# A change to a kernel

A Trainium2 kernel in Tile. Each change is traced through the code before it is run; then its result is given, and at the end why.

## The inputs

From the reference program:

~~~python
kernel_name = 'mk_gnn_preln_d1_gnn_r8_1a4c0d'
_drawn_inputs = setup_inputs
def setup_inputs(seed: int=0):
    np.random.seed(seed)
    _w = jnp.asarray
    def _rec_inputs():
        import jax
        import jax.numpy as jnp
        _gk = jax.random.key(seed)
        x = -0.0005121 + 1.001 * jax.random.normal(jax.random.fold_in(_gk, 1), (6250, 64), jnp.float32)
        _s = jax.random.randint(jax.random.fold_in(_gk, 2), (100000,), 0, 6250, jnp.int32)
        _d = jax.random.randint(jax.random.fold_in(_gk, 3), (100000,), 0, 6250, jnp.int32)
        _loop = jnp.arange(6250, dtype=jnp.int32)
        src = jnp.concatenate([_s, _d, _loop])
        dst = jnp.concatenate([_d, _s, _loop])
        _o = jnp.argsort(dst, stable=True)
        src = src[_o]
        dst = dst[_o]
        edge_attr_64 = -8.16379e-05 + 0.999858 * jax.random.normal(jax.random.fold_in(_gk, 12), (206250, 64), jnp.float32)
        return (x, src, dst, edge_attr_64)
    x, src, dst, edge_attr_64 = _rec_inputs()
    def _L0_gnn_setup():
        import jax, jax.numpy as jnp
        import numpy as np
        N_NODES = 6250
        N_EDGES = 200000
        HID = 64
        key = jax.random.key(seed)
        ks = jax.random.split(key, 8)
        node_feat = jax.random.normal(ks[0], (N_NODES, HID), dtype=jnp.float32)
        edge_feat = jax.random.normal(ks[1], (N_EDGES, HID), dtype=jnp.float32)
        src = jax.random.randint(ks[2], (N_EDGES,), 0, N_NODES, dtype=jnp.int32)
        dst = jax.random.randint(ks[3], (N_EDGES,), 0, N_NODES, dtype=jnp.int32)
        s1 = 1.0 / np.sqrt(HID)
        s2 = 1.0 / np.sqrt(2 * HID)
        W1 = jax.random.uniform(ks[4], (HID, 2 * HID), jnp.float32, -s1, s1)
        b1 = jax.random.uniform(ks[5], (2 * HID,), jnp.float32, -s1, s1)
        W2 = jax.random.uniform(ks[6], (2 * HID, HID), jnp.float32, -s2, s2)
        b2 = jax.random.uniform(ks[7], (HID,), jnp.float32, -s2, s2)
        return {'node_feat': node_feat, 'edge_feat': edge_feat, 'src': src, 'dst': dst, 'W1': W1, 'b1': b1, 'W2': W2, 'b2': b2}
    _L0_gnn_all = _L0_gnn_setup()
    _L0_gnn_in = {k: v for k, v in _L0_gnn_all.items() if k in ('W1', 'b1', 'W2', 'b2')}
    del _L0_gnn_all
    return {'x': x, 'src': src, 'dst': dst, 'edge_attr_64': edge_attr_64, 'L0_gnn_W1': _L0_gnn_in['W1'], 'L0_gnn_b1': _L0_gnn_in['b1'], 'L0_gnn_W2': _L0_gnn_in['W2'], 'L0_gnn_b2': _L0_gnn_in['b2']}
def setup_inputs(seed=0):
    import zlib
    import numpy as np
    out = dict(_drawn_inputs(seed))
    spreads = {}
    factors = {'L0_gnn_b1': 7.07, 'L0_gnn_b2': 3.761}
    for name, (base, spread) in spreads.items():
        noise = np.random.default_rng([zlib.crc32(name.encode()), seed]).standard_normal(out[name].shape)
        drawn = base * np.exp(spread * noise) if base else spread * noise
        out[name] = jnp.asarray(drawn.astype(out[name].dtype))
    for name, factor in factors.items():
        out[name] = (out[name] * factor).astype(out[name].dtype)
    return out
~~~

## The kernel

This version passes the check below. Parts that the changes do not touch are left out, as marked.

~~~python
import struct
from contextlib import ExitStack
import concourse.bass as bass
import concourse.tile as tile
from concourse import mybir
from concourse.bass import ds
from concourse.masks import make_identity
from concourse._compat import with_exitstack
F32 = mybir.dt.float32
BF16 = mybir.dt.bfloat16
I32 = mybir.dt.int32
I16 = mybir.dt.int16
# ... lines 13 to 16 left out
OP = mybir.AluOpType
AX = mybir.AxisListType
PSUM = bass.MemoryType.PSUM
P = 128
N = 6250
E = 206250
D = 64
HID = 128
EPS = 1e-5
NP = 126
J = 8
G = -(-E // (P * J))
# ... lines 29 to 39 left out
QP = 32
# ... lines 41 to 44 left out
GP = 20
GA = G - GP
EA = GA * P * J
JL = 4
assert (E - (G - 1) * P * J) <= P * JL and J % JL == 0
HI = 49
LO_BITS = 7
DST_BITS = 13
V = 3
SLOTS = 127
NX = 14
BT = 84
BN = V * BT
NW = 23
SB = 6
ST = 6
STEPS = BT // ST
FRESH = 8
# ... lines 63 to 77 stand in the diff
LAST_CHUNKS = ((4, 4), (8, 8))
HOT_AT = (3, 6, 10)
LAST_HOT_AT = (2, 5)
TAKE = 0
PLACE = 3
GROUPS = (1, 3)
LAST_GROUPS = (1, 5)
LAYERS = {11: 2}
LAST_LAYERS = {1: 2, 4: 2, 7: 2}
BY_VECTOR = 24
BTL = 56
PAIR = 2 * ST
WPC = 64
# ... lines 91 to 95 left out
FAR = 16383
# ... lines 97 to 100 left out
NT = -(-NC // RC)
L1 = 256
NR = GN * P * J // L1 // P
Q1 = 64
QA = Q1 + P
assert Q1 % 32 == 0 and Q1 + 96 <= GA < QA
DUMP = N + 2
A8 = 8
WS = 4
WL = 2
WE = 4
MARK = 0x4300
DIGIT_BITS = 0x4200
ONE = 0x3c
TOP = 0x60
HOTS = 3
ROWS = 2
EB = 36
HT = 18
R = 7 * EB
assert EB % HT == 0 and HT % ST == 0 and 32 * WS == P and 32 * WL >= HI and STEPS % 2 == 0 and FRESH % 2 == 0
# ... lines 122 to 127 left out
NEED_P = N - 31 * GP - 6
OPENING_US = 25.0
QUIET_GATHERS = 8
def four_bytes(byte):
    return struct.unpack("<f", bytes([byte] * 4))[0]
@with_exitstack
def gnn_kernel(ctx: ExitStack, tc: tile.TileContext, x, src_t, dst_t, dst_g, edge, w1, b1, w2, b2, out):
# ... lines 135 to 140 left out
    assert max(pairs) == NP and 2 * sum(pairs) == N
    def nodes(b):
        return start[b + 1] - start[b]
    def columns_of_block(b):
        return BN if b < NW - 1 else BTL * V
    def block_of(n):
        b = min(n // STEPS, NW - 1)
        return b, n - b * STEPS
    consts = ctx.enter_context(tc.tile_pool(name="consts", bufs=1))
    dram = ctx.enter_context(tc.tile_pool(name="dram", bufs=1, space=bass.MemoryType.DRAM))
    ps = ctx.enter_context(tc.tile_pool(name="ps", bufs=2, space=PSUM))
    work = ctx.enter_context(tc.tile_pool(name="work", bufs=2))
    small = ctx.enter_context(tc.tile_pool(name="small", bufs=1))
    table = dram.tile([HI * P, D], F32, name="table")
    packed = dram.tile([QA * P * J, 1], I32, name="packed")
    packed_1 = dram.tile([(Q1 + 1) * P * J, 1], I32, name="packed_1")
    agg = consts.tile([P, ACOLS], F32, name="sums")
    kq = consts.tile([P, 2, R, 2, 2], BF16, name="kq")
# ... lines 159 to 164 stand in the diff
    pr = pools[0].__enter__()
    order = tc.manual_schedule()
    order.__enter__()
# ... lines 168 to 173 stand in the diff
    nc.sync.dma_start(dstn[:Q1 + 1, 0], dst_rows[:Q1 + 1])
    firstp_i = pr.tile([1, GP + GA % 2], I32, name="firstp_i")
    nc.scalar.dma_start(firstp_i.rearrange("o (q h k) -> o q h k", h=2, k=1),
# ... lines 177 to 183 stand in the diff
        queue.dma_start(xl[:, h0:h1, :], x[h0 * P:h1 * P, :].rearrange("(h l) d -> l h d", l=P))
    nc.sync.dma_start(xl[:N % P, HI - 1, :], x[N - N % P:, :])
    load_x(0, nc.sync)
    load_x(1, nc.sync)
    zero = small.tile([P, 1], F32, name="zero")
    nc.vector.memset(zero, 0.0)
    starts = small.tile([1, NT * RC], F32, name="starts")
    nc.vector.memset(starts, 0.0)
    ones = consts.tile([P, P], F32, name="ones")
    nc.vector.memset(ones, 1.0)
    onesb = small.tile([P, P], BF16, name="onesb")
    nc.vector.memset(onesb, 1.0)
    minus = pr.tile([P, P], BF16, name="minus")
# ... lines 197 to 203 stand in the diff
                             bias=float(FAR << DST_BITS))
    parts = [(0, Q1), (Q1, GA)]
    srcf = src.bitcast(F32)
    pts = {}
    def src_turn(k):
        a, z = parts[k]
        nc.scalar.activation(srcf[:, a * J:z * J], src[:, a * J:z * J], AF.Copy)
        pts[k] = ps.tile([P, J, P], F32, tag="pc", name="psrc")
        for j in range(J):
            nc.tensor.transpose(pts[k][:z - a, j, :], srcf.rearrange("p (g j) -> p g j", j=J)[:, a:z, j], ident)
    HW = V * P
# ... lines 215 to 223 left out
    shift = consts.tile([P, 2 * P], F32, name="shift")
# ... lines 225 to 227 left out
    iota = consts.tile([P, WR], F32, name="iota")
    nc.gpsimd.iota(iota, pattern=[[1, WR]], base=0, channel_multiplier=0,
                   allow_small_or_imprecise_dtypes=True)
    iota_a = consts.tile([P, A8], BF16, name="iota_a")
    nc.gpsimd.iota(iota_a, pattern=[[4, A8]], base=P, channel_multiplier=0,
                   allow_small_or_imprecise_dtypes=True)
    iota_w = consts.tile([P, WE], BF16, name="iota_w")
# ... lines 235 to 237 left out
    for k, of in enumerate((1.0 - W, 0.5, WQ - 0.5)):
        nc.gpsimd.memset(edge_w[:, k:k + 1], of)
    needed = small.tile([1, GP], F32, name="needed")
    nc.gpsimd.iota(needed, pattern=[[31, GP]], base=NEED_P, channel_multiplier=0,
# ... lines 242 to 244 left out
    begins_i = pr.tile([P, NC], I32, name="begins_i")
# ... lines 246 to 254 left out
    select = consts.tile([P, W], F32, name="select")
    nc.gpsimd.memset(select, 1.0)
    for q in range(JQ):
        part = select[q * QP:(q + 1) * QP, :]
        nc.gpsimd.affine_select(part, part, pattern=[[1, W]], compare_op=OP.is_equal, fill=0.0, base=-QS[q],
                                channel_multiplier=-1)
        nc.gpsimd.affine_select(part, part, pattern=[[0, W]], compare_op=OP.is_ge, fill=0.0, base=WQ - 1,
# ... lines 262 to 265 left out
    squares_at, rows_at = 0, HI * D
    junk_at = rows_at + 8 * L1
    stat_at = rows_at + 11 * L1
    assert stat_at + 4 * HI + IC <= ACOLS and junk_at + L1 // 2 <= stat_at
# ... lines 270 to 272 left out
    nc.vector.tensor_tensor(from_hw, firsts.unsqueeze(2).to_broadcast([P, NR, IC + 1]),
                            iota_hw.unsqueeze(1).to_broadcast([P, NR, IC + 1]), op=OP.is_ge)
# ... lines 275 to 279 left out
    nc.vector.tensor_tensor(in_hw, from_hw[:, :, :IC], from_hw[:, :, 1:], op=OP.subtract)
    less = pr.tile([P, NR, P], BF16, tag="less", name="less")
    nc.vector.tensor_tensor(less, rest.unsqueeze(2).to_broadcast([P, NR, P]),
                            iota_v.unsqueeze(1).to_broadcast([P, NR, P]), op=OP.is_lt)
# ... lines 284 to 291 left out
    row_i = agg[:, stat_at + 4 * HI:stat_at + 4 * HI + IC].bitcast(I32)
# ... lines 293 to 302 left out
    identb = consts.tile([P, P], BF16, name="identb")
# ... lines 304 to 308 left out
    nc.gpsimd.memset(limit[:, :4], float(Q1 * P * J))
    nc.gpsimd.memset(limit[:, 4:], float(EA))
    first = small.tile([P, IC, 2], F32, name="first")
    first_i = small.tile([P, IC], I32, name="first_i")
    rows_of = {}
    def fetch_row(i):
        at = rows_at + i % 7 * L1 if i < 14 else rows_at + 7 * L1
        rows_of[i] = agg[:, at:at + L1].bitcast(I32)
        gather(rows_of[i], dst_g.rearrange("q h (r k) -> (q h r) k", k=L1), row_i[:, i:i + 1])
    def seek(i0, n):
        for i in range(i0, i0 + n):
            nc.scalar.activation(agg[:, junk_at:junk_at + L1 // 2].bitcast(BF16), rows_of[i], AF.Sign,
                                 bias=nhalf[:, i:i + 1], accum_out=first[:, i, 1:2])
# ... lines 322 to 326 left out
    rel = consts.tile([P, NT * RC, JQ, JP], BF16, name="rel")
    dst_p = consts.tile([P, GP, J], I32, name="dst_p")
    rel_p = dst_p.bitcast(F32)
    base_i = consts.tile([1, GP], I32, name="base_i")
    row2 = small.tile([P, GP], F32, name="row2")
    starts_i = small.tile([1, NC], I32, name="starts_i")
    cols = small.tile([P, NT + 1], F32, name="cols")
    cols_i = small.tile([P, NT], I32, name="cols_i")
    known = {}
    def chunk_starts(c0, c1, tag="po", bufs=1):
# ... lines 337 to 341 left out
        known["s", c0] = px
    def chunk_rows(c0, c1):
        px = known.pop(("s", c0))
        s = starts[:, c0:c1]
        nc.vector.tensor_scalar(s, px[:1, :c1 - c0], float(G * P * J - CE), None, op0=OP.min)
        nc.vector.tensor_copy(starts_i[:, c0:c1], s)
    def chunk_quarters(t0, t1):
# ... lines 349 to 351 left out
        nc.vector.tensor_tensor(quarters, starts[:, t0 * RC:t1 * RC].unsqueeze(2).to_broadcast([1, n, JQ]),
                                row_e.unsqueeze(1).to_broadcast([1, n, JQ]), op=OP.add)
        known["q", t0] = quarters
    def chunk_column(px, t, of):
        nc.tensor.matmul(px[:, t:t + 1], of.rearrange("o c q -> o (c q)"), ones[0:1, 0:1], start=True, stop=True)
    def chunk_columns(t0, t1):
        if ("t", t0) not in known:
            known["t", t0] = ps.tile([P, NT + 1], F32, tag="po", name="pcols", bufs=1)
        quarters = known.pop(("q", t0))
        for t in range(t0, t1):
            chunk_column(known["t", t0], t, quarters[:, (t - t0) * RC:(t - t0 + 1) * RC, :])
    def chunk_numbers():
        known["t", 0] = ps.tile([P, NT + 1], F32, tag="po", name="pcols", bufs=1)
        chunk_column(known["t", 0], NT, row_n)
    def chunk_index(t0, t1):
        px = known.pop(("t", t0))
# ... lines 368 to 371 left out
    pvs = {}
    dsts = {}
    def fetch_dst(t):
        dsts[t] = late.tile([P, CQ], I32, tag="dstq", bufs=2, name="dstq")
        gather(dsts[t], dst_g.rearrange("q h (k o) -> (q h k) o", o=1), cols_i[:, t:t + 1])
    def chunk_nodes(t):
        dst = dsts.pop(t)
        relq = dst.bitcast(F32)
        nc.vector.tensor_scalar(relq, dst, cols[:, NT:], float(CN * RC * t), op0=OP.subtract, op1=OP.subtract)
        nc.vector.scalar_tensor_tensor(relq, iota_q, cols[:, t:t + 1], relq, op0=OP.subtract, op1=OP.max)
        known["n", t] = relq
    def chunk_turn(t):
        relq = known.pop(("n", t)).rearrange("r (p k) -> r k p", k=JP)
        pt = ps.tile([P, JP, P], F32, tag="po", name="pdst", bufs=1)
        for k in range(JP):
            nc.tensor.transpose(pt[:, k, :], relq[:, k, :], ident)
        nc.scalar.activation(rel[:, t * RC:(t + 1) * RC].rearrange("p c q k -> p (c q) k"),
                             pt.rearrange("p k r -> p r k"), AF.Copy)
# ... lines 390 to 399 left out
    def load_chunk(u, k):
# ... lines 401 to 403 left out
        if k == 0:
            first_edges[u] = nc.values_load_multi_w_load_instructions(
                starts_i[0:1, c:c + n], engines=[mybir.EngineType.SP], min_val=0, max_val=G * P * J - CE,
                skip_runtime_bounds_check_because="sums of edges before, at most that by a min")[1]
            feats[u] = {}
        if k < n:
            feats[u][k] = work.tile([P, CT, D], F32, name="feat", bufs=FEATS)
            nc.sync.dma_start(feats[u][k].rearrange("p (q k) d -> p q (k d)", q=JQ),
                              edge[ds(first_edges[u][k], CE), :].rearrange("(q p k) d -> p q (k d)", p=P, k=JP))
    def load(u):
        for k in range(GB):
            load_chunk(u, k)
    hot_of = {}
    by_node = {}
    def chunk_hot(u):
        _, c, n, _ = units[u]
        hot_of[u] = work.tile([P, GB, CT, WQ], F32, tag="hotf", name="hotf")
        nc.vector.tensor_tensor(hot_of[u][:, :n].rearrange("p c j w -> p (c j) w"),
                                rel[:, c:c + n].rearrange("p c q k -> p (c q k)").unsqueeze(2)
                                .to_broadcast([P, n * CT, WQ]),
                                iota[:, :WQ].unsqueeze(1).to_broadcast([P, n * CT, WQ]), op=OP.is_equal)
    def chunk_sum(u, c):
        _, _, n, i = units[u]
        at = (i * GB + c) * D
        for k in range(JP):
            for q in range(JQ):
                j = q * JP + k
                nc.tensor.matmul(bank[q * QP:q * QP + WQ, at:at + D], hot_of[u][:, c, j, :], feats[u][c][:, j, :],
# ... lines 432 to 434 left out
    def take_sums(b):
        n = sum(units[u][2] for u in of_block[b]) * D
# ... lines 437 to 444 left out
    def ring_from(b):
        return min(c for _, _, c in ring_runs(b, 0, columns_of_block(b)))
    def at_columns(b, a, z):
        return [(u, v, c - ring_from(b)) for u, v, c in ring_runs(b, a, z)]
    def chunk_place(u):
        b, c, n, i = units[u]
        for k in range(n):
            o = (c + k) * CN - start[b]
            at = (i * GB + k) * D
            for a, z, to in at_columns(b, o, o + CN):
                nc.tensor.matmul(pvs[b][k * D:(k + 1) * D, to:to + z - a], by_node[b][:, at:at + D],
                                 select[:, a - o:z - o], start=False, stop=False)
    def tiles_of(g):
        return J if g < G - 1 else JL
    to_add = []
    done_at = [0] * G
    def add_sums():
        for g, pa in to_add:
            done_at[g] = max(made)
            to = agg[:, ds(bases.pop(g), W)]
# ... lines 465 to 467 left out
    def group_hot(g):
        n = tiles_of(g)
        hot_g[g] = spare["hotp"][g % GB]
        nc.vector.tensor_tensor(hot_g[g][:, :n], rel_p[:, g - GA, :n].unsqueeze(2).to_broadcast([P, n, W]),
                                iota[:, :W].unsqueeze(1).to_broadcast([P, n, W]), op=OP.is_equal)
    def sum_group(g, tiles):
        b = g % GB
        pa = bank[:, 512 - GB * W:].rearrange("p (b w) -> p b w", b=GB)[:, b, :]
        hot = hot_g.pop(g)
        n = tiles_of(g)
        for j in range(n):
            k = j % 2 * D
            nc.tensor.matmul(pa[k:k + D, :], tiles[:, j, :], hot[:, j, :], start=(j < 2), stop=(j >= n - 2))
        sum_p = spare["sum_p"][:, b, :]
        nc.scalar.activation(sum_p, pa, AF.Copy)
        to_add.append((g, sum_p))
    def read_bases(g, n):
        got = nc.values_load_multi_w_load_instructions(
            base_i[0:1, g - GA:g - GA + n], engines=[mybir.EngineType.DVE], min_val=0, max_val=N - 1,
            skip_runtime_bounds_check_because="clamped to 0 .. N - 1 where base_i is written")[1]
        bases.update({g + i: got[i] for i in range(n)})
    xh = xl
    stat = agg[:, stat_at:stat_at + 4 * HI].rearrange("p (k h) -> p k h", k=4)
    mean, var, rs, rt = (stat[:, k, :] for k in range(4))
    squares = {}
    def wide(a, h0, h1):
        return a[:, h0:h1].unsqueeze(2).to_broadcast([P, h1 - h0, D])
    def norm_mean(k):
        h0, h1 = thirds[k]
        nc.vector.tensor_reduce(mean[:, h0:h1], xh[:, h0:h1], AX.X, OP.add)
    def norm_center(k):
        h0, h1 = thirds[k]
        nc.vector.scalar_tensor_tensor(xh[:, h0:h1], wide(mean, h0, h1), -1.0 / D, xh[:, h0:h1], op0=OP.mult, op1=OP.add)
        part = agg[:, squares_at + h0 * D:squares_at + h1 * D].rearrange("p (h d) -> p h d", d=D)
        nc.scalar.activation(part, xh[:, h0:h1], AF.Square)
        squares[k] = part
    def norm_var(k):
        h0, h1 = thirds[k]
        nc.vector.tensor_reduce(var[:, h0:h1], squares.pop(k), AX.X, OP.add)
    def norm_root():
        nc.vector.tensor_scalar(var, var, 1.0 / D, EPS, op0=OP.mult, op1=OP.add)
        nc.scalar.activation(rt, var, AF.Sqrt)
    def norm_scale():
        nc.vector.reciprocal(rs, rt)
        nc.vector.tensor_tensor(rt, rs, rs, op=OP.mult)
        nc.vector.tensor_tensor(rt, rt, var, op=OP.mult)
        nc.vector.tensor_scalar(rt, rt, -0.5, 1.5, op0=OP.mult, op1=OP.add)
        nc.vector.tensor_tensor(rs, rs, rt, op=OP.mult)
    def norm_h(k):
        h0, h1 = thirds[k]
        nc.vector.scalar_tensor_tensor(xh[:, h0:h1], xh[:, h0:h1], 0.0, wide(rs, h0, h1), op0=OP.max, op1=OP.mult)
        nc.sync.dma_start(table.rearrange("(l h) d -> l h d", l=P)[:, h0:h1, :], xh[:, h0:h1])
    uppers = {}
    def split_upper(k):
        h0, h1 = thirds[k]
# ... lines 523 to 533 stand in the diff
        pool[0] += CLEAR_US
        nc.gpsimd.memset(agg[:, a:z], 0.0)
    def fetch_words(i0, n, p, index):
        words_of[i0] = late.tile([P, 2, P], I32, name="words", bufs=2)
        for i in range(n):
            gather(words_of[i0][:p, i, :], packed_1[:, :] if i0 < 4 else packed[:, :], index[i])
# ... lines 540 to 546 stand in the diff
        a, z = parts[k]
        nc.scalar.activation(srcl[:z - a, k], pts[k][:z - a].rearrange("q j p -> q p j"), AF.Copy)
    def src_merge(k):
        n = (Q1 + 1, P)[k]
        nc.vector.scalar_tensor_tensor(dstn[:n, k], dstn[:n, k], DST_BITS, srcl[:n, k].rearrange("q p j -> q (p j)"),
                                       op0=OP.logical_shift_left, op1=OP.bitwise_or)
# ... lines 553 to 562 stand in the diff
    norm_center(0)
    norm_center(1)
# ... lines 565 to 574 stand in the diff
    nc.tensor.matmul(pe, ones[0:1, :], firstp, start=True, stop=True)
    norm_mean(2)
    norm_center(2)
    norm_var(0)
    for i in range(7, 9):
        fetch_row(i)
    norm_var(1)
    seek(2, 2)
    for i in range(9, 11):
        fetch_row(i)
    src_turn(1)
    seek(4, 3)
# ... lines 587 to 609 stand in the diff
        nc.vector.scalar_tensor_tensor(index, index, float(HI), tmp, op0=OP.mult, op1=OP.add)
    def find_groups():
        nc.vector.tensor_scalar(base_i, row2[0:1, :], 0.0, float(N - 1), op0=OP.max, op1=OP.min)
        nc.vector.tensor_tensor(rel_p, dst_p, row2.unsqueeze(2).to_broadcast([P, GP, J]), op=OP.subtract)
    unpacked = {}
    def unpack(i0, n, p, base, checked, code=None):
        words = words_of.pop(i0)[:p, :n]
        to = {}
        low = words.bitcast(I16).rearrange("p i (s o) -> p i s o", o=2)[..., 0]
        node = late.tile([P, 2, P], I32, name="node")[:p, :n]
        near = late.tile([P, 2, P], I16, name="near")[:p, :n]
        other = node.bitcast(I16)
# ... lines 622 to 628 left out
        def offsets():
            nc.vector.tensor_scalar(node, words, DST_BITS, None, op0=OP.logical_shift_right)
            for i in range(n):
                nc.vector.tensor_scalar(near[:, i], node[:, i], base[:, i:i + 1], float(V),
                                        op0=OP.subtract, op1=OP.min)
# ... lines 634 to 661 left out
    def turn_values(i, p):
        code = unpacked.pop(i)
# ... lines 664 to 673 left out
    def key_copies(i, q, cols):
        pk = turned["k", i] if q == 0 else turned.pop(("k", i))
        for a, n, at in in_ring(cols):
            nc.scalar.activation(
                kq[:, q, at:at + n].rearrange("s i k o -> s (i k) o"),
                pk[:, q, a:a + n].rearrange("s i k -> s (i k)").unsqueeze(2).to_broadcast([P, 2 * n, 2]),
                AF.Copy)
    def value_powers(i, cols):
        pw = turned.pop(("v", i))
        for a, n, at in in_ring(cols):
            nc.scalar.activation(
                kv[:, at:at + n].rearrange("s i k o -> s (i k) o"),
                pw[:, a:a + n].rearrange("s i k -> s (i k)").unsqueeze(2).to_broadcast([P, 2 * n, 2]),
                AF.Copy)
    def turn(i, p, cols):
        turn_keys(i, p)
        turn_values(i, p)
        for q in range(2):
            key_copies(i, q, cols)
        value_powers(i, cols)
# ... lines 694 to 697 left out
    def columns(i):
        a, z = i * P, min(i * P + P, NWIN)
        mid = min(max(SX, a), z)
        return [(u - a, v - a, u + o) for u, v, o in ((a, mid, 0), (mid, z, NX)) if u < v]
    second_n = consts.tile([1, NX], I32, name="second_n")
# ... lines 703 to 709 left out
    def second_next():
# ... lines 711 to 714 left out
        flags["next"] = pn
    def second_flags():
        ends, pn = flags["ends"], flags.pop("next")
# ... lines 718 to 720 left out
    def second_ranks():
# ... lines 722 to 724 left out
        for i in range(IC - 1):
            nc.tensor.matmul(prk[:, i + 1:], onesb, flag[:, i:i + 1].to_broadcast([P, IC - 1 - i]),
                             start=False, stop=(i == IC - 2))
        flags["rank"] = prk
    def second_picks():
        flag, ends, prk = flags["flag"], flags["ends"], flags.pop("rank")
        fl = small.tile([P, 4, IC], F32, name="fl")
        rank, one = fl[:, 0, :], fl[:, 1, :]
        of = fl[:, 2:4, :].rearrange("p a i -> p i a")
        nc.vector.tensor_scalar(of[:, :, 0], nfirst, float(V), None, op0=OP.add)
        nc.vector.tensor_scalar(of[:, :, 1], ends[:, :IC], float(SLOTS), float(EA), op0=OP.add, op1=OP.min)
        nc.vector.tensor_scalar(one, nfirst, float(DUMP), None, op0=OP.subtract)
        nc.vector.scalar_tensor_tensor(rank, prk, 1.0, flag, op0=OP.add, op1=OP.mult)
        pick = late.tile([P, IC, NX], F32, tag="part", name="pick")
        nc.vector.tensor_tensor(pick, rank.unsqueeze(2).to_broadcast([P, IC, NX]),
                                iota[:, 1:NX + 1].unsqueeze(1).to_broadcast([P, IC, NX]), op=OP.is_equal)
        flags["pick"], flags["of"], flags["one"] = pick, of, one
    def second_words():
        pick, of, one = flags["pick"], flags["of"], flags["one"]
        pxn = ps.tile([P, 2 + NX], F32, tag="po", name="pxn", bufs=1)
        px, pn = pxn[:, :2], pxn[:, 2:]
        for i in range(IC):
            nc.tensor.matmul(px[:NX, :], pick[:, i, :], of[:, i, :], start=(i == 0), stop=(i == IC - 1))
# ... lines 748 to 750 left out
    def second_found():
        px, pn = flags.pop("found")
        second_i = small.tile([NX, 1], I32, name="second_i")
        nc.vector.tensor_copy(second_i, px[:NX, 1:2])
        nc.vector.tensor_scalar(second_b, px[:NX, 0:1], float(V), None, op0=OP.subtract)
        nc.vector.tensor_scalar(second_n, pn[:1, :], float(DUMP), float(DUMP), op0=OP.add, op1=OP.min)
        flags["i"] = second_i
    def second_fetch():
        pool[0] += WORDS_US / 2
        fetch_words(2 * PC, 1, NX, [flags.pop("i")[:, :]])
# ... lines 761 to 764 left out
    def outside(k):
        over = ps.tile([P, 512], F32, tag="po", name="over", bufs=1)[:, :GP * J]
        nc.scalar.activation(over, rel_p.rearrange("p g j -> p (g j)"), AF.Relu, scale=1.0 if k else -1.0,
                             bias=edge_w[:, 0:1] if k else 0.0, accum_out=bad[:, k:k + 1])
    def inside_rel(n):
        part, k = divmod(n, 2)
        m = NC * CT // RP
        a = rel[:, :NC].rearrange("p c q k -> p (c q k)")[:, part * m:(part + 1) * m]
        over = ps.tile([P, 512], F32, tag="po", name="over", bufs=1)[:, :m]
        nc.scalar.activation(over, a, AF.Sign, scale=-1.0 if k else 1.0, bias=edge_w[:, 1 + k:2 + k],
                             accum_out=bad[:, 2 + n:3 + n])
    def limits():
# ... lines 777 to 783 left out
        known["b"] = pb
    odd_i = small.tile([1, 1], I32, name="odd_i")
    def limits_found():
        pb = known.pop("b")
# ... lines 788 to 797 left out
    def encode(k):
        c, n = k * EB % R, min(EB, TILES - k * EB)
        at = work.tile([P, EB, 2, A8], BF16, name="at", bufs=1)
        of = work.tile([P, EB, 2, WE], BF16, name="of", bufs=1)
        for to, iota_k, m, key in ((at, iota_a, A8, kq[:, 0]), (of, iota_w, WE, kq[:, 1])):
            nc.vector.tensor_tensor(
                to[:, :n].rearrange("s i k (m o) -> s (i k) m o", o=2),
                iota_k.rearrange("s (m o) -> s m o", o=2).unsqueeze(1).to_broadcast([P, 2 * n, m // 2, 2]),
                key[:, c:c + n].rearrange("s i k o -> s (i k) o").unsqueeze(2).to_broadcast([P, 2 * n, m // 2, 2]),
                op=OP.is_equal)
        pairs_of = of[:, :n].rearrange("s i k (m o) -> s (i k) m o", o=2)
        nc.vector.tensor_tensor(pairs_of, pairs_of, kv[:, c:c + n].rearrange("s i k o -> s (i k) o").unsqueeze(2)
                                .to_broadcast([P, 2 * n, WE // 2, 2]), op=OP.mult)
        codes[k] = at, of
    def rows_of_tiles(j):
        if j * HT >= TILES:
            return
        at, of = codes[j * HT // EB]
        o, n = j * HT % EB, min(HT, TILES - j * HT)
        hot = hotb[:, j % HOTS]
        for k, c, m in ((0, 0, WS), (1, WS * A8, WL)):
            nc.vector.tensor_tensor(
                hot[:SLOTS, :n, c:c + m * A8].rearrange("s i (w a) -> s i w a", a=A8),
                at[:SLOTS, o:o + n, k].unsqueeze(2).to_broadcast([SLOTS, n, m, A8]),
                of[:SLOTS, o:o + n, k, :m].unsqueeze(3).to_broadcast([SLOTS, n, m, A8]), op=OP.mult)
        hots[j] = hot.bitcast(F8)
    def count(n):
# ... lines 825 to 827 left out
        for j in range(m):
            hot = hots[(t0 + j) // HT][:, (t0 + j) % HT]
            nc.tensor.matmul(pc[:, j * WPC:j * WPC + HI], hot[:, :P], hot[:, P:P + HI], start=True, stop=True)
        b, s = block_of(n - 1)
        own = HI - (BY_VECTOR if n == NSTEP - 1 else 0)
        of = pc.bitcast(U8).rearrange("p (m h k) -> p h m k", h=WPC, k=4)
        for u, v, c in ring_runs(b, s * SC, s * SC + m * V):
            to = ring[:, :, c:c + v - u].rearrange("p h (m k) -> p h m k", k=V)
            u, v = u // V - s * ST, v // V - s * ST
            cuts = [0, PART[3], own] if s == STEPS - 2 else [0, own]
            for h0, h1 in zip(cuts, cuts[1:]):
                nc.scalar.activation(to[:, h0:h1], of[:, h0:h1, u:v, :V], AF.Copy)
            if own < HI:
                nc.vector.tensor_copy(to[:, own:], of[:, own:HI, u:v, :V])
    def products(b, a, z):
        if a == 0:
# ... lines 844 to 850 stand in the diff
    at = [0]
    def cut(n):
        at[0] += n
        assert at[0] <= HI * D
        return after[:, at[0] - n:at[0]]
    kept = [(b, min(b + XB, NW), b // XB % 2) for b in range(0, NW, XB)] + [(NW, NB, 2)]
    xs = [cut(n * 2 * D)[:NP].rearrange("p (b k d) -> p b k d", b=n, k=2) for n in (XB, XB, NB - NW)]
    hids = [cut(2 * BN)]
    spare["sum_p"] = cut(GB * W).rearrange("p (b w) -> p b w", b=GB)
    spare["by_node"] = cut(BN // CN * D)
    tail = cut(NX * V)
# ... lines 862 to 866 left out
    def add_products(b):
        pv = pvs.pop(b)
# ... lines 869 to 878 left out
    def add_seconds(k):
        n = min(2, NX - k)
        node = nc.values_load_multi_w_load_instructions(
            second_n[0:1, k:k + n], engines=[mybir.EngineType.DVE], min_val=0, max_val=DUMP,
            skip_runtime_bounds_check_because="sums of a node's number and 0, at most DUMP by a min")[1]
# ... lines 884 to 886 left out
    def residual(g):
        b0, b1, slot = kept[g]
        assert all(b in stored for k in range(g) if kept[k][2] == slot for b in range(*kept[k][:2]))
        b = b0
        while b < b1:
            z = b + 1
            while z < b1 and pairs[z] == pairs[b]:
                z += 1
            to = xs[slot][:, b - b0:z - b0]
            if pairs[b] < NP:
# ... lines 897 to 899 left out
    def add_b2(g):
        b0, b1, slot = kept[g]
        n = 2 * (b1 - b0)
        biased.update(range(b0, b1))
        to = xs[slot][:, :b1 - b0].rearrange("p b k d -> p (b k) d")
        nc.vector.tensor_tensor(to, to, b2s.unsqueeze(1).to_broadcast([NP, n, D]), op=OP.add)
# ... lines 906 to 908 left out
    def mlp_hidden(bs, k=0):
# ... lines 910 to 912 left out
        nc.tensor.matmul(ph, w1s, agg[:, a:z], start=True, stop=True)
        outs[bs] = hids[k][:, :z - a]
        nc.scalar.activation(outs[bs], ph, AF.Relu, bias=b1s)
    def mlp_product(bs, k=0):
        hid = outs[bs]
        po = ps.tile([P, 2, 2, D], F32, tag="pc" if k else "po", name="po", bufs=2 if k else 1)
        for i, b in enumerate(bs):
            a = start[b] - start[bs[0]]
            for k in range(2):
                nc.tensor.matmul(po[:pairs[b], i, k, :], hid[:, a + k:a + 2 * pairs[b]:2], w2s, start=True, stop=True)
# ... lines 923 to 927 left out
    def rows_of_x(bs):
        assert all(b in biased for b in bs)
        slot, b0 = next((slot, b0) for b0, b1, slot in kept if b0 <= bs[0] and bs[-1] < b1)
        return xs[slot][:pairs[bs[0]], bs[0] - b0:bs[-1] + 1 - b0]
    def mlp_add(bs):
        po = outs.pop(bs)
        for of, i in alike(bs):
            y = rows_of_x(of)
            nc.vector.tensor_tensor(y, po[:pairs[of[0]], i:i + len(of)], y, op=OP.add)
    def mlp_store(bs):
        stored.update(bs)
        for of, _ in alike(bs):
            nc.sync.dma_start(out[start[of[0]]:start[of[-1] + 1], :].rearrange("(b p k) d -> p b k d", b=len(of), k=2),
                              rows_of_x(of))
    parts_of = {}
    rows_of_h = {}
    def load_h(g):
        parts_of[g] = work.tile([P, J, D], F32, name="pfeat", bufs=ROWS)
# ... lines 946 to 952 left out
    def fetch_h(g):
        if g >= G:
            return
        rows_of_h[g] = work.tile([P, J, D], F32, name="hrows", bufs=ROWS)
        for j in range(tiles_of(g)):
            queue.append((GATHER_US, lambda j=j: gather(
                rows_of_h[g][:, j, :], table[:, :], src_p[:, (g - GA) * J + j:(g - GA) * J + j + 1])))
# ... lines 960 to 962 left out
    def pool_until(us):
        while queue and pool[0] <= us and (left[0] > 0 or queue[0][0] == 0.0):
            cost, f = queue.pop(0)
# ... lines 966 to 970 left out
        left[0] = QUIET_GATHERS
        pool[0] = max(pool[0], clock((b + 1) * STEPS) + LAND_US)
    def add_rows(g):
        n = tiles_of(g)
        to = parts_of[g][:, :n]
        nc.vector.tensor_tensor(to, to, rows_of_h.pop(g)[:, :n], op=OP.add)
        fetch_h(g + ROWS)
    def features_h(g):
        read_bases(g, 1)
        sum_group(g, parts_of.pop(g))
        if g + ROWS < G:
# ... lines 982 to 995 stand in the diff
    chunk_numbers()
    pools[0].__exit__(None, None, None)
    ring = ctx.enter_context(pools[1]).tile([P, HI, (STEPS + FRESH) * SC], F32R, name="ring")
    def src_rows():
        src_hi = late.tile([P, GP * J], I32, tag="part", name="src_hi")
        table_rows(src_p, src_hi)
    def store_list():
        everything = packed.rearrange("(q k) o -> q (k o)", k=P * J)
# ... lines 1004 to 1021 stand in the diff
        89: [lambda: chunk_rows(2 * RC, NC)],
        90: [lambda: chunk_quarters(2, NT)],
        93: [lambda: chunk_columns(2, NT)],
        95: [lambda: chunk_index(2, NT)],
        100: [lambda: outside(0), lambda: outside(1)],
        (NW - 1) * STEPS + 8: [limits],
        (NW - 1) * STEPS + 9: [limits_found],
    }
    for i, n in zip(range(7, IC), SEEKS):
        before.setdefault(n, []).append(lambda i=i: seek(i, 1))
    for k, n in enumerate(CLEARS):
        before.setdefault(n, []).append(lambda k=k: clear(k, len(CLEARS)))
    for n in range(2 * RP):
        before.setdefault(106 + 14 * n, []).append(lambda n=n: inside_rel(n))
    for k in range(3):
        before.setdefault(SPLITS[k], []).append(lambda k=k: split_upper(k))
        before.setdefault(SPLITS[k] + 1, []).append(lambda k=k: split_lower(k))
# ... lines 1039 to 1051 left out
    def turn_later(n, i, p, cols):
        for k, f in TURN:
            (turns if f in "kv" else tops).setdefault(n + k, []).append(
                {"k": lambda: turn_keys(i, p), "v": lambda: turn_values(i, p), "0": lambda: key_copies(i, 0, cols),
                 "1": lambda: key_copies(i, 1, cols), "p": lambda: value_powers(i, cols)}[f])
    for i in range(1, IC):
        c0, c1 = columns(i)[0][2], columns(i)[-1][2] + columns(i)[-1][1] - columns(i)[-1][0]
        n = min((n for n in range(deadline(c0) + 1 - TURN[-1][0]) if n % STEPS in (TURNS if i > 2 else (3,) if i < 2 else (5,)) and c1 - R <= encoded(n)),
                key=lambda n: (i > 2 and TURNS.index(n % STEPS), -n))
        if i > 1 and i % 2 == 0:
            steps = [n - k for k in ((23, 22, 9, 7, 5) if i > 2 else (4, 3, 2, 1, 1))]
            before.setdefault(max(steps[0] - 16, 3), []).append(lambda i=i: i > 2 and queue.insert(
# ... lines 1064 to 1070 stand in the diff
                                       .rearrange("p (a b c s) -> p a b c s", a=3, b=2, c=2)), [n - 4, n - 3, n - 2, n - 1, n - 1])
    turn_later(n, 2 * PC, NX, [(0, NX, SX)])
    for t in range(1, NT):
        n = 78 + 14 * t
        before.setdefault(n, []).append(lambda t=t: t > 1 and queue.insert(0, (GATHER_US, lambda: fetch_dst(t))))
        n = 48 if t == 1 else 87 + 14 * t
        before.setdefault(n, []).append(lambda t=t: chunk_nodes(t))
        before.setdefault(n + 2 + (t > 1), []).append(lambda t=t: chunk_turn(t))
    def clock(n):
        return n * HEAD_US if n < STEPS else STEPS * HEAD_US + (n - STEPS) * STEP_US
    for g in range(len(kept)):
        n = 86 + 4 * g if g < 2 else 94 if kept[g][2] == 2 else max(XB * g * STEPS + 10, 102 + 2 * STEPS * g)
        before.setdefault(n, []).append(lambda g=g: residual(g))
# ... lines 1084 to 1093 left out
        if all(b in made_ready for b in bs):
# ... lines 1095 to 1101 left out
    for b in range(NW):
        n = b * STEPS
        for u, at_c, at_h in zip(of_block[b], FIRST_CHUNKS if b == 0 else CHUNKS if b < NW - 1 else LAST_CHUNKS,
                                 FIRST_HOT_AT if b == 0 else HOT_AT if b < NW - 1 else LAST_HOT_AT):
# ... lines 1106 to 1113 left out
    h_next = added = GA
# ... lines 1115 to 1124 left out
    for n in range(NSTEP):
# ... lines 1126 to 1146 left out
        of = LAYERS if b < NW - 1 else LAST_LAYERS
        if s in of and ready:
            mlp(ready.pop(0), n, of[s])
        for f in later.pop(n, []) + turns.pop(n, []):
# ... lines 1151 to 1171 left out
    early = [m for m in ready if m[0] < NW]
    late_layers = sorted((m,) for m in range(NW, NB) if m not in queued or (m,) in ready)
    rest = range(h_next, G)
    for g in rest[:GB]:
        group_hot(g)
    for g in range(added, min(h_next + ROWS, G)):
        add_rows(g)
        pool_until(1e9)
    def last_group(g):
# ... lines 1181 to 1184 left out
        if g + ROWS < G:
# ... lines 1186 to 1188 left out
    slot = {}
    def fill(n):
        z = min(done[0] + n, HI)
# ... lines 1192 to 1195 left out
        slot[m] = len(slot) % 3
# ... lines 1197 to 1212 left out
    if early:
        hidden(early[0])
# ... lines 1215 to 1217 left out
    if early:
        output(early[0])
    layers_of(early[1:])
# ... lines 1221 to 1227 left out
    fill(HI)
# ... lines 1229 to 1231 left out
    for g in range(GA, G):
        assert done_at[g] <= 31 * (g - GA) + NEED_P, (g, done_at[g], 31 * (g - GA) + NEED_P)
    order.__exit__(None, None, None)
    odd = nc.values_load(odd_i, min_val=0, max_val=4)
    with tc.If(odd > 0):
        nc.vector.memset(agg, 0.0)
        firsts_of = hotb[:, 0].rearrange("p i w -> p (i w)")[:, :G].bitcast(F32)
        bases_of = hotb[0:1, 1].rearrange("p i w -> p (i w)")[:, :G]
        top = small.tile([P, 2, 2], F32, name="top")
        dst4 = [work.tile([P, P * J // 2], I32, tag="feat", bufs=FEATS, name="dst4") for _ in range(4)]
        for k in range(4):
            nc.sync.dma_start(dst4[k], dst_g[:, k // 2, k % 2 * (P * J // 2):(k % 2 + 1) * (P * J // 2)])
        wides = [work.tile([1, G], dt, tag="hotf", name="wides") for dt in (F32, I32)]
        for which in (OP.min, OP.max):
# ... lines 1246 to 1249 left out
            nc.vector.tensor_tensor(diag2, ident.unsqueeze(2).to_broadcast([P, P, 2]),
                                    top[:, :, 0].unsqueeze(1).to_broadcast([P, P, 2]), op=OP.mult)
            pe2 = ps.tile([P, GN], F32, tag="po", name="pe2", bufs=1)
            nc.tensor.matmul(pe2, ones, diag2.rearrange("p q h -> p (q h)"), start=True, stop=True)
            if which == OP.min:
                nc.vector.tensor_copy(firsts_of, pe2[:, :G])
                nc.vector.tensor_scalar(bases_of, firsts_of[0:1, :], 0.0, float(N - 1), op0=OP.max, op1=OP.min)
        nc.vector.tensor_tensor(wides[0], pe2[0:1, :G], firsts_of[0:1, :], op=OP.subtract)
        nc.vector.tensor_scalar(wides[1], wides[0], float(WR), None, op0=OP.add)
        nc.vector.tensor_scalar(wides[1], wides[1], WR_BITS, None, op0=OP.arith_shift_right)
        with tc.For_i(0, G, 1) as g:
            feat = work.tile([P, J, D], F32, tag="pfeat", bufs=ROWS, name="feat2")
            hsrc = work.tile([P, J, D], F32, tag="hrows", bufs=ROWS, name="hsrc")
# ... lines 1263 to 1265 left out
            index = work.tile([P, J], I32, name="index", bufs=1)
            nc.sync.dma_start(index, src_t[:, ds(g * J, J)])
            index_hi = work.tile([P, J], I32, name="index_hi", bufs=1)
            table_rows(index, index_hi)
            dst_1 = work.tile([P, J], I32, name="dst_1", bufs=1)
            nc.sync.dma_start(dst_1, dst_t[:, ds(g * J, J)])
            left = work.tile([P, J], F32, name="left", bufs=1)
            nc.vector.tensor_tensor(left, dst_1, firsts_of[:, ds(g, 1)].to_broadcast([P, J]), op=OP.subtract)
# ... lines 1274 to 1278 left out
            with tc.For_i(0, more, 1) as w:
                hot = work.tile([P, J, WR], F32, tag="hrows", bufs=ROWS, name="hotr")
                nc.vector.tensor_tensor(hot, left.unsqueeze(2).to_broadcast([P, J, WR]),
                                        iota.unsqueeze(1).to_broadcast([P, J, WR]), op=OP.is_equal)
                nc.vector.tensor_scalar(left, left, float(WR), None, op0=OP.subtract)
                pr2 = ps.tile([D, WR], F32, tag="po", name="pr2", bufs=1)
# ... lines 1285 to 1288 left out
                nc.vector.tensor_tensor(agg[:D, ds(at_n, WR)], agg[:D, ds(at_n, WR)], pr2, op=OP.add)
# ... lines 1290 to 1296 left out
def kernel(x, src, dst, edge_attr_64, L0_gnn_W1, L0_gnn_b1, L0_gnn_W2, L0_gnn_b2):
# ... lines 1298 to 1301 left out
    src_t = np.full(G * P * J, N, src.dtype)
    src_t[:E] = src
    dst_g = np.full(GN * P * J, dst[-1], dst.dtype)
    dst_g[:E] = dst
    edge_p = np.zeros((G * P * J, D), edge.dtype)
    edge_p[:E] = edge
    def by_tiles(a):
        return np.ascontiguousarray(a[:G * P * J].reshape(G, P, J).transpose(1, 0, 2).reshape(P, G * J))
    arrays = {
        "x": np.ascontiguousarray(x),
        "src_t": by_tiles(src_t),
        "dst_t": by_tiles(dst_g),
        "dst_g": dst_g.reshape(P, 2, P * J),
        "edge": edge_p,
        "w1": np.ascontiguousarray(L0_gnn_W1),
        "b1": np.ascontiguousarray(L0_gnn_b1),
        "w2": np.ascontiguousarray(L0_gnn_W2),
        "b2": np.ascontiguousarray(L0_gnn_b2),
    }
    nc = bacc.Bacc("TRN2", target_bir_lowering=False, num_devices=1)
    args = [nc.dram_tensor(f"in_{k}", a.shape, mybir.dt.from_np(a.dtype), kind="ExternalInput").ap()
            for k, a in arrays.items()]
    args.append(nc.dram_tensor("out_y", (N, D), F32, kind="ExternalOutput").ap())
# ... lines 1325 to 1328 left out
~~~

## The check

Each version is built for the chip and then run in the instruction-level simulator with its race detector on. The run must end, and the outputs must be finite and agree with the reference within bounds. A version can fail by a data race, a semaphore race, a deadlock, NaN or inf, wrong values, a read of memory that it has not written, or a refusal by the build. The simulator fills memory that was never written with NaN and refuses most reads of bytes that still belong to an earlier tile. Tile gives a tile its slot at its first write; tiles of one tag take their slots in the order in which the code first writes them, while other ready work may be reordered; a deadlock over slots is found when the kernel is built. The race detector takes semaphore waits and drains, with what follows from them, as order. Queue order serves between TensorE's matmuls and transposes, except in the row-tile case below; on another engine it does not order a compute instruction's write after an earlier compute instruction's read, whatever the distance. It also counts as data races, when nothing orders them, two engines on one PSUM bank and 32-partition quadrant, reads included; two matmuls from different row tiles of one tiling mode into one bank and quadrant; and two Pool instructions in which different Q7 cores both read or both write the same 16 partitions, the cores being counted from each operand's start partition. A wait on an engine's compute instruction covers its earlier compute instructions. Most reads of SBUF or PSUM bytes last written under another tensor's name are refused, padding included.

## Change 1, to the kernel above

~~~diff
--- before.py
+++ after.py
@@ -63,15 +63,15 @@
 SC = ST * V
 TURNS = (13, 8, 3)
 TURN = ((0, "k"), (1, "0"), (2, "1"), (2, "v"), (3, "p"))
-SPLITS = (9, 14, 16)
+SPLITS = (8, 12, 15)
 SEEKS = (30, 34, 38, 44, 48, 52, 56, 59)
 CLEARS = (33, 65, 70, 75, 28)
 SECOND = (63, 64, 65, 66, 67, 68, 69, 70)
 PART = (0, 0, 12, 12, 24, 24, 36, 36, HI)
 CHUNKS = ((9, 9), (11, 11), (13, 13))
 FEATS = 6
-FIRST_CHUNKS = ((13, 13), (15, 15), (16, 16))
-FIRST_HOT_AT = (9, 11, 14)
+FIRST_CHUNKS = ((15, 15), (16, 16), (17, 17))
+FIRST_HOT_AT = (12, 13, 16)
 FIRST_ADD = 38
 FIRST_TAKE = 5
 FIRST_PLACE = 6
@@ -159,6 +159,8 @@
     kv = consts.tile([P, R, 2, 2], BF16, name="kv")
     hotb = consts.tile([P, HOTS, HT, (WS + WL) * A8], I32, name="hotb")
     late = ctx.enter_context(tc.tile_pool(name="late", bufs=1))
+    thirds = [(0, 16), (16, 32), (32, HI)]
+    h2 = {0: ctx.enter_context(tc.tile_pool(name="part", bufs=1, side="right")).tile([P, 16, 2 * D], F32R, name="h2")}
     halves = [tc.tile_pool(name=n, bufs=1, side="right", reuse_waits="tile") for n in ("packs", "parts")]
     early = halves[0].__enter__()
     pools = [tc.tile_pool(name=n, bufs=1, reuse_waits="tile") for n in ("lists", "other")]
@@ -168,6 +170,7 @@
     firsts_i = pr.tile([P, NR], I32, name="firsts_i")
     nc.sync.dma_start(firsts_i.unsqueeze(2), dst_g.rearrange("q h (r k) -> q (h r) k", k=L1)[:, :, 0:1])
     src = pr.tile([P, GA * J], I32, name="src")
+    srcl = early.tile([P, 2, P, J], I32, name="srcl")
     dstn = early.tile([P, 2, P * J], I32, name="dstn")
     dst_rows = dst_g.rearrange("q h k -> (q h) k")
     nc.scalar.dma_start(src[:, :Q1 * J], src_t[:, :Q1 * J])
@@ -177,7 +180,6 @@
                         dst_g[GA // 2:G // 2, :, 0:1].unsqueeze(0))
     xl = consts.tile([P, HI, D], F32, tag="x", name="xl")
     nc.gpsimd.memset(xl[:, HI - 1, :], 0.0)
-    thirds = [(0, 16), (16, 32), (32, HI)]
     def load_x(k, queue):
         h0, h1 = thirds[k]
         h1 = min(h1, HI - 1)
@@ -197,7 +199,6 @@
     nc.vector.memset(minus, -1.0)
     root = small.tile([P, 1], F32, name="root")
     nc.scalar.activation(root, zero, AF.Sqrt)
-    srcl = early.tile([P, 2, P, J], I32, name="srcl")
     def src_fill(k):
         part, z = ((srcl[Q1:Q1 + 32, 0], zero[Q1:Q1 + 32]), (srcl[96:, 1], zero[96:]))[k]
         nc.scalar.activation(part.rearrange("q p j -> q (p j)"), z.to_broadcast([32, P * J]), AF.Copy,
@@ -523,11 +524,11 @@
         at = squares_at + h0 * D
         upper = agg[:, at:at + (h1 - h0) * D].rearrange("p (h d) -> p h d", d=D)
         nc.vector.tensor_scalar(upper.bitcast(I32), xh[:, h0:h1].bitcast(I32), -4096, None, op0=OP.bitwise_and)
-        nc.scalar.activation(known["h2"][:, h0:h1, :D], upper, AF.Copy)
+        nc.scalar.activation(h2[k][:, :, :D], upper, AF.Copy)
         uppers[k] = upper
     def split_lower(k):
         h0, h1 = thirds[k]
-        nc.vector.tensor_tensor(known["h2"][:, h0:h1, D:], xh[:, h0:h1], uppers.pop(k), op=OP.subtract)
+        nc.vector.tensor_tensor(h2[k][:, :, D:], xh[:, h0:h1], uppers.pop(k), op=OP.subtract)
     def clear(k, n):
         c = start[SB + 1]
         a, z = c + (ACOLS - c) * k // n, c + (ACOLS - c) * (k + 1) // n
@@ -540,7 +541,7 @@
     def fetch_pair(i0):
         n = min(2, IC - i0)
         fetch_words(i0, n, P, [first_i[:, i:i + 1] for i in range(i0, i0 + n)])
-    for i in range(4):
+    for i in range(5):
         fetch_row(i)
     fixed = hotb[96:].bitcast(F32)
     def src_copy(k):
@@ -553,10 +554,27 @@
     src_copy(0)
     load_x(2, nc.scalar)
     src_fill(1)
+    for part, byte in ((fixed[:, :, :, :WS * A8], ONE), (fixed[:, :, :, WS * A8:], TOP)):
+        nc.scalar.activation(part, zero[96:].unsqueeze(2).unsqueeze(3).to_broadcast(list(part.shape)), AF.Copy, bias=four_bytes(byte))
     src_merge(0)
     nc.sync.dma_start(packed_1.rearrange("(q k) o -> q (k o)", k=P * J), dstn[:Q1 + 1, 0])
+    w1s = consts.tile([P, HID], F32, name="w1s")
+    nc.sync.dma_start(w1s[:D, :], w1)
+    nc.sync.dma_start(w1s[D:, :], w1)
+    w2s = consts.tile([HID, D], F32, name="w2s")
+    nc.sync.dma_start(w2s, w2)
+    b1s = consts.tile([HID, 1], F32, name="b1s")
+    nc.sync.dma_start(b1s, b1.rearrange("(p o) -> p o", o=1))
+    b2s = consts.tile([NP, D], F32, name="b2s")
+    nc.sync.dma_start(b2s, b2.partition_broadcast(NP))
+    src_p = consts.tile([P, GP * J], I32, name="src_p")
+    nc.sync.dma_start(src_p, src_t[:, GA * J:])
+    nc.sync.dma_start(dst_p, dst_t.rearrange("p (g j) -> p g j", j=J)[:, GA:, :])
     nc.sync.dma_start(src[:, Q1 * J:], src_t[:, Q1 * J:GA * J])
-    nc.sync.dma_start(dstn[:, 1], dst_rows[Q1:QA])
+    for e in range(J // JL):
+        part, of = slice(e * P * JL // J, (e + 1) * P * JL // J), slice((G - 1) * J + e * JL, (G - 1) * J + (e + 1) * JL)
+        nc.sync.dma_start(src_p[part, (GP - 1) * J:(GP - 1) * J + JL], src_t[:P * JL // J, of])
+        nc.sync.dma_start(dst_p[part, GP - 1, :JL], dst_t[:P * JL // J, of])
     norm_mean(0)
     norm_mean(1)
     seek(0, 2)
@@ -565,10 +583,8 @@
     place(0, 2)
     words_of = {}
     fetch_pair(0)
-    for i in range(4, 7):
+    for i in range(5, 7):
         fetch_row(i)
-    nc.gpsimd.memset(fixed[:, :, :, :WS * A8], four_bytes(ONE))
-    nc.gpsimd.memset(fixed[:, :, :, WS * A8:], four_bytes(TOP))
     firstp = pr.tile([1, GP], F32, name="firstp")
     nc.vector.tensor_copy(firstp, firstp_i[:, GA % 2:])
     pe = ps.tile([P, GP], F32, tag="po", name="pe", bufs=1)
@@ -587,23 +603,6 @@
     for i in range(11, 13):
         fetch_row(i)
     nc.scalar.activation(row2, pe, AF.Copy)
-    src_copy(1)
-    w1s = consts.tile([P, HID], F32, name="w1s")
-    nc.sync.dma_start(w1s[:D, :], w1)
-    nc.sync.dma_start(w1s[D:, :], w1)
-    w2s = consts.tile([HID, D], F32, name="w2s")
-    nc.sync.dma_start(w2s, w2)
-    b1s = consts.tile([HID, 1], F32, name="b1s")
-    nc.sync.dma_start(b1s, b1.rearrange("(p o) -> p o", o=1))
-    b2s = consts.tile([NP, D], F32, name="b2s")
-    nc.sync.dma_start(b2s, b2.partition_broadcast(NP))
-    src_p = consts.tile([P, GP * J], I32, name="src_p")
-    nc.sync.dma_start(src_p, src_t[:, GA * J:])
-    nc.sync.dma_start(dst_p, dst_t.rearrange("p (g j) -> p g j", j=J)[:, GA:, :])
-    for e in range(J // JL):
-        part, of = slice(e * P * JL // J, (e + 1) * P * JL // J), slice((G - 1) * J + e * JL, (G - 1) * J + (e + 1) * JL)
-        nc.sync.dma_start(src_p[part, (GP - 1) * J:(GP - 1) * J + JL], src_t[:P * JL // J, of])
-        nc.sync.dma_start(dst_p[part, GP - 1, :JL], dst_t[:P * JL // J, of])
     def table_rows(index, tmp):
         nc.vector.tensor_scalar(tmp, index, LO_BITS, None, op0=OP.logical_shift_right)
         nc.vector.tensor_scalar(index, index, P - 1, None, op0=OP.bitwise_and)
@@ -844,7 +843,8 @@
             pvs[b] = ps.tile([P, 512], F32, tag="pv", name="pv")[:, :columns_of_block(b)]
         c = ring_from(b)
         for h in range(a, z):
-            nc.tensor.matmul(pvs[b], known["h2"][:, h, :], ring[:, h, c:c + columns_of_block(b)], start=(h == 0), stop=(h == HI - 1))
+            k = next(k for k in range(3) if h < thirds[k][1])
+            nc.tensor.matmul(pvs[b], h2[k][:, h - thirds[k][0], :], ring[:, h, c:c + columns_of_block(b)], start=(h == 0), stop=(h == HI - 1))
     after = consts.tile([P, HI * D], F32, tag="x", name="after")
     XB = 4
     spare = {}
@@ -982,14 +982,17 @@
             load_h(g + ROWS)
     for g in range(GA, GA + 2):
         load_h(g)
+    nc.sync.dma_start(dstn[:, 1], dst_rows[Q1:QA])
     for f in unpack_pair(0):
         f()
     turn(0, P, columns(0))
+    src_copy(1)
     place(2, 5)
     norm_var(2)
     norm_root()
     chunk_starts(0, 2 * RC, "pc", 2)
     encode(0)
+    turn(1, P, columns(1))
     rows_of_tiles(0)
     chunk_rows(0, 2 * RC)
     chunk_quarters(0, 2)
@@ -1004,18 +1007,21 @@
         nc.sync.dma_start(everything[Q1:], dstn[:, 1])
         nc.sync.dma_start(everything[:Q1], dstn[:Q1, 0])
         halves[0].__exit__(None, None, None)
-        known["h2"] = ctx.enter_context(halves[1]).tile([P, HI, 2 * D], F32R, name="h2")
+        parts_h = ctx.enter_context(halves[1])
+        for k in (1, 2):
+            h2[k] = parts_h.tile([P, thirds[k][1] - thirds[k][0], 2 * D], F32R, name=f"h2_{k}")
     before = {
         2: [lambda: chunk_columns(0, 2), lambda: chunk_index(0, 2), lambda: fetch_dst(0), lambda: fetch_dst(1),
             lambda: fetch_pair(2), lambda: [fetch_h(g) for g in range(GA, GA + ROWS)],
             lambda: [fetch_row(i) for i in range(13, IC)]],
         3: [norm_scale],
-        4: [lambda: src_merge(1), store_list],
-        5: [lambda: norm_h(0), lambda: chunk_nodes(0), lambda: load(0)],
-        6: [lambda: chunk_turn(0), lambda: load(1)],
+        5: [lambda: norm_h(0), lambda: load(0)],
+        6: [lambda: load(1)],
         8: [lambda: load(2)],
-        11: [lambda: norm_h(1)],
-        13: [lambda: norm_h(2), src_rows],
+        10: [lambda: src_merge(1), store_list, lambda: chunk_nodes(0)],
+        11: [lambda: chunk_turn(0), lambda: norm_h(1)],
+        14: [lambda: norm_h(2)],
+        18: [src_rows],
         61: [lambda: place(7, IC - 7)],
         26: [find_groups],
         87: [lambda: chunk_starts(2 * RC, NC)],
@@ -1064,7 +1070,8 @@
                 0, (WORDS_US * 2, lambda: fetch_pair(i))))
             unpack_later(lambda i=i: unpack_pair(i), steps)
         assert n <= (NW - 1) * STEPS + 7
-        turn_later(n, i, P, columns(i))
+        if i > 1:
+            turn_later(n, i, P, columns(i))
     n = 82
     assert n + TURN[-1][0] <= deadline(SX)
     unpack_later(lambda: unpack(2 * PC, 1, NX, second_b, NX, after[:, :3 * 2 * 2 * P // 2].bitcast(I16)
~~~

### Trace

1. The diff in order.
- Constants: `SPLITS` 9,14,16 -> 8,12,15. `FIRST_CHUNKS` -> 15,16,17. `FIRST_HOT_AT` -> 12,13,16.
- A new right-side pool "part" holds `h2[0]`, opened before `halves`. `thirds` moves up, and `srcl` is created before its old place in `early`.
- `split_upper`/`split_lower` write `h2[k]` from column 0 instead of `known["h2"][:, h0:h1]`.
- `fetch_row` runs over 0..4, then 5..6.
- The constant fill of `fixed` (`hotb[96:]`) moves from two Pool memsets to two ScalarE copies.
- The loads of weights, `src_p` and `dst_p` move earlier. The load of `dstn[:, 1]` moves later.
- `src_copy(1)` moves behind `turn(0, ...)`, so `pts[1]` (PSUM tag "pc") lives longer.
- `turn(1, ...)` runs between `encode(0)` and `rows_of_tiles(0)`, and `turn_later` skips i = 1.
- `products` picks a third per h.
- `store_list` creates `h2[1]` and `h2[2]`. Head steps: merge and store 4 -> 10, `chunk_nodes(0)` 5 -> 10, `chunk_turn(0)` 6 -> 11, `norm_h(2)` 13 -> 14, `norm_h(1)` at 11 as before, `src_rows` 13 -> 18.

2. Space on the right side. Before: `srcl` 2·128·8·4 = 8192 B plus `dstn` 2·1024·4 = 8192 B, then `h2` 49·128·4 = 25088 B. After: `h2[0]` is 16·128·4 = 8192 B, held throughout. The first phase is 8192 + 16384 = 24576 B. The second is 8192 + 16·512 + 17·512 = 25088 B. The maximum is unchanged. "part" is entered first and `halves[0]` leaves before `halves[1]` enters, so stack order holds.

3. Does every `h2[k]` exist and hold data before use? `split_upper(0)` at 8 writes `h2[0]`, which exists from the start. `store_list` at 10 makes `h2[1]` and `h2[2]`. `split_upper(1)` is at 12 and its lower half at 13; `split_upper(2)` is at 15 and its lower half at 16. The inputs come from `norm_h` at 5, 11 and 14, each earlier than its split (8, 12, 15). All splits are earlier in code than before.

4. Index arithmetic in `products`. h = 0 gives k = 0, column 0. h = 15 gives k = 0, column 15. h = 16 gives k = 1, column 0. h = 31 gives k = 1, column 15. h = 32 gives k = 2, column 0. h = 48 gives k = 2, column 16 of 17. `start=(h == 0)` and `stop=(h == HI - 1)` are unchanged. Correct. The second half's tiles lie over `srcl`/`dstn` bytes, but both halves of every column are written under the new names first. The stores that read `dstn` come before the pool exit, and the pools use `reuse_waits="tile"`.

5. The ScalarE fill. `fixed[:, :, :, :32]` has shape [32, 3, 18, 32]. `zero[96:].unsqueeze(2).unsqueeze(3)` is [32,1,1,1], broadcast to it. Both start at partition 96. The value is 0·1 + bias in fp32. 0x3c3c3c3c and 0x60606060 are finite normal fp32 numbers, so the bits survive. The two slices cover all 48 words. `rows_of_tiles` overwrites rows up to 126 later in code, leaving row 127 as the constant. The engine change is sound, and `zero` is written by VectorE earlier.

6. `srcl` and `dstn`. GA = 202 - 20 = 182, so `src_copy(1)` writes 182 - 64 = 118 rows and `src_fill(1)` had written 96..127. The fill stays before the copy, so rows 96..117 get real data and 118..127 the filler. `dstn[:, 1]` is loaded before the loop and read by `src_merge(1)` at 10. The columns of k = 0 are stored to `packed_1` earlier and not altered. Pair 2 at step 2 uses `packed_1` (`i0 < 4`). The first use of `packed` is pair 4: its tile column 512 is needed near step 85, and its fetch is queued at n - 39, far beyond step 10. No unwritten read appears.

7. Does `turn(1)` overwrite ring entries that are still needed? Columns 128..255 modulo R = 252 reach entries 0..3, or up to 17 with the NX shift. `encode(0)` reads entries 0..35 and stands before `turn(1)` in code. `encode(1)` needs 36..71, untouched. `unpack_pair(0)` has supplied i = 1, since `fetch_pair(0)` fetched two.

8. PSUM slots are the sharper question. "pc" has 2 slots of 4 KiB, "pv" 2 slots of 2 KiB, "po" 1 and `bank` 1, which fills the 8 banks that the Trainium skill's PSUM page gives. `chunk_numbers()` holds the only "po" slot until `chunk_index(0, 2)` at step 2, so neither `turn(0)` nor `turn(1)` can take "po". `turn` creates keys and values before any copy, two live tiles.

9. If both are "pc", `turn(0)` would meet `pts[1]`, still unread until `src_copy(1)`. `turn(1)` would meet `px` of `chunk_starts(0, 2 * RC, "pc", 2)`, unread until `chunk_rows`. Either would leave one "pc" slot for the keys and the values, a slot deadlock at build only if the key copies could not run first. If at least one is "pv", at most one extra "pc" slot is needed and both places close, since no `pvs` tile exists yet. The tile lines of `turn_keys` and `turn_values` are left out. `chunk_starts` takes "pc" rather than the otherwise idle "pv", which agrees with turns living in "pv", but that does not prove it.

10. Chunk buffers. FEATS = 6 holds three units of two chunks. "hotf" has 2 slots: hot at 12 and 13, sums at 15 and 16, hot of unit 2 at 16 (after the unit 0 sum at 15), and block 1 hot at 17 (after the unit 1 sum at 16). Block 1's second hot at 20 follows the sum at 17. `rel` is written by `chunk_turn(0)` at 11, before hot at 12. `take_sums(0)` with FIRST_TAKE = 5 would fall at 19, after 17. The loads of block 1 are in left-out lines.

11. `src_rows` at 18. `fetch_h` at step 2 only queues lambdas; they read `table` and converted `src_p` when popped. A pop between 14 and 18 would gather with raw indices, in bounds yet wrong. The first pop depends on `pool[0]`, `LAND_US` and the left-out loop lines. The printed lines show no pop that early.

12. Early loads. `dst_p` and `src_p` are allocated before their DMAs, and the tail overwrites still follow the main loads. `dst_p` is first used by `find_groups` at 26. `fetch_row(4)` has its own ring place, and reuse starts at row 7, whose code order against `seek(0, 2)` is unchanged.

13. Weighing. No printed line shows a certain fault. The riskiest access is the "pc" slot held by `pts[1]` across `turn(0)`, and by `px` across `turn(1)`. A build-time deadlock is the leading alternative, followed by wrong gathers from late `src_rows`. The new bytes of `h2` are closed by `store_list` at 10 before `split_upper(1)` at 12. The forecast leans to a pass.

Verdict before the run: it passes the check (chance of passing: 66 in 100).

### Result

The version passed the check.

## Why change 1 passed

A near version deadlocked:

~~~text
DeadlockException: Deadlock detected!
Tile h2_583 (needed by I-639, InstActivation from kernel.py::527) is waiting for a slot of tag 'h2' (without tag= or offset=, a tile's tag is its name) of pool 'parts' (bufs=1); all of that tag's slots are held by h2_582.
Tile feat_781 (needed by I-782, InstDMACopy from kernel.py::412) is waiting for a slot of tag 'feat' (without tag= or offset=, a tile's tag is its name) of pool 'work' (bufs=6); all of that tag's slots are held by feat_547, feat_549, feat_686, feat_700, feat_720, feat_734.
If the tiles on a line above must be live at the same time, raise bufs= for their tag or give some of them another tag.
[cut]
~~~

From that version to this one:

~~~diff
--- before.py
+++ after.py
@@ -1010,5 +1010,5 @@
         parts_h = ctx.enter_context(halves[1])
         for k in (1, 2):
-            h2[k] = parts_h.tile([P, thirds[k][1] - thirds[k][0], 2 * D], F32R, name="h2")
+            h2[k] = parts_h.tile([P, thirds[k][1] - thirds[k][0], 2 * D], F32R, name=f"h2_{k}")
     before = {
         2: [lambda: chunk_columns(0, 2), lambda: chunk_index(0, 2), lambda: fetch_dst(0), lambda: fetch_dst(1),
~~~

The easiest place to break is the split of `h2` into thirds that must be live together. In `products`, every block runs h from 0 to 48 and reads `h2[0]`, `h2[1]` and `h2[2]`, so block 0 already needs all three, and so do all later blocks.

`h2[0]` has its own pool, "part". `h2[1]` and `h2[2]` share "parts", opened with `bufs=1`. The message states the deciding rule: without `tag=` or `offset=`, a tile's tag is its name. With `name=f"h2_{k}"` the two tiles have two tags, hence one slot each.

The near version differs only in `name="h2"`. Both tiles then share one slot. `h2_582` took it, and `h2_583` waited, needed by I-639, an InstActivation, which is the copy in `split_upper`. The holder is the k = 1 tile, since it is written first. It is released only after the last block's matmuls, yet each block's matmuls from h = 32 on read the k = 2 tile, whose write waits for that release. The `feat` line is likely a consequence: the chunk buffers stop being freed once the sequence is stuck.

In the kernel before the change, one tile held all 49 columns, so no sharing could arise. The build finds the cycle, so nothing reaches a chip.

The trace in hindsight. The forecast was right. Steps 3, 4 and 13 closed write order and indices of `h2`, and step 2 closed its bytes (24576, then 25088). None asked how many slots the tag gives the two tiles of "parts", the check on which the near version broke; the trace never mentions `name=f"h2_{k}"`. Step 8 is false in one point: `chunk_numbers()` stands after `turn(0, ...)`, `turn(1, ...)` and `chunk_quarters(0, 2)` in code, so its "po" tile does not keep the turns from taking "po". Steps 8 and 9 also rested on the left-out tile lines of `turn_keys` and `turn_values`; step 10 on left-out chunk lines; step 11 on the left-out queue lines. The pass settles their doubts: the "pc" tiles cause no slot deadlock, and the later `src_rows` causes no wrong gather that the check detects.

To carry over. When one tile is split into several that are live together, check that each has its own tag, through its name or `tag=`, or that `bufs` covers them all. A byte total that fits does not show that the slots exist.
